# A change to a kernel

A Trainium2 kernel in raw Bass for eight cores. Each change is traced through the code before it is run; then its result is given, and at the end why.

## The inputs

From the reference program:

~~~python
kernel_name = 'mk_recurrent_d1_jaxref_r8_1c3831'
~~~

The reference program's inputs, by name, type and shape, before any split over the cores:

~~~text
L0_attn_x: float32 [32, 256, 128]
L0_attn_rel_pos: float32 [16, 256]
L0_attn_in_proj_w: float32 [384, 128]
L0_attn_in_proj_b: float32 [384]
L0_attn_out_w: float32 [128, 128]
L0_attn_out_b: float32 [128]
L0_attn_w1: float32 [512, 128]
L0_attn_b1: float32 [512]
L0_attn_w2: float32 [128, 512]
L0_attn_b2: float32 [128]
L0_attn_ln1_g: float32 [128]
L0_attn_ln1_b: float32 [128]
L0_attn_ln2_g: float32 [128]
L0_attn_ln2_b: float32 [128]
L0_ffn_W_r: float32 [128, 128]
L0_ffn_W_k: float32 [128, 128]
L0_ffn_W_v: float32 [128, 128]
L0_ffn_mu_r: float32 [128]
L0_ffn_mu_k: float32 [128]
~~~

## The kernel

This version passes the check below. Parts that the changes do not touch are left out, as marked.

~~~python
from contextlib import ExitStack
import numpy as np
import concourse.bass as bass
from concourse import mybir
CORES = 8
ALL_BATCHES, SEQ, EMB, HEADS = 32, 256, 128, 16
BATCHES = ALL_BATCHES // CORES
PAIRS = BATCHES // 2
LAST, LATE = BATCHES - 1, BATCHES - 2
HEAD_DIM = EMB // HEADS
TILE = 128
TT = SEQ // TILE
HIDDEN = 4 * EMB
FT = HIDDEN // TILE
EPS = 1e-5
BOTH_SCALE, BOTH_OFFSET = 1 + EPS, EPS * EPS
MASKED = -1e30
QSCALE = HEAD_DIM ** -0.5
HALF = HEADS // 2
GROUP = 4
ROWS = 32
GROUPS = HEADS // GROUP
ALL_GROUPS = BATCHES * GROUPS
SCORES = TILE + SEQ
UNITS = 3
SQUARE = 32
TURN_LAG = 1
VALUE_LAG = 2
CHAIN = 5
THIRD_BY_VECTOR = (1, 4, 8, 11, 12)
HELD = 4
WARM_PRODUCTS = 11
HOLD_PRODUCTS = 4
C_ID = 0
C_WQ = C_ID + EMB
C_WK_ATT = C_WQ + EMB
C_BQ = C_WK_ATT + EMB
C_BK = C_BQ + 1
# ... lines 39 to 42 left out
C_MR = C_L2 + 1
C_MK = C_MR + 1
C_BV = C_MK + 1
C_B1 = C_BV + 1
C_MASK = C_B1 + FT
C_MIX = C_MASK + GROUPS
C_WV_ATT = C_MIX
C_WR = C_WV_ATT + EMB
C_WK = C_WR + EMB
C_WV = C_WK + EMB
C_MLP = C_WV + EMB
C_WO = C_MLP
C_W1 = C_WO + EMB
C_W2 = C_W1 + HIDDEN
C_BO = C_W2 + HIDDEN
C_B2 = C_BO + EMB
C_ALL = C_B2 + EMB
F32 = mybir.dt.float32
BF16 = mybir.dt.bfloat16
ALU = mybir.AluOpType
ACT = mybir.ActivationFunctionType
def group_heads(grp):
    return [grp // 2 * HALF + 2 * j + grp % 2 for j in range(GROUP)]
def first_step(b):
    return (b + 1) * GROUPS - 1 + VALUE_LAG
def gated_block(nc, x, consts, rel_qk, out):
    with ExitStack() as ctx:
        def sb(name, shape, dt=F32):
            return ctx.enter_context(nc.sbuf_tensor(name, shape, dt))
        def sem(name):
            return ctx.enter_context(nc.semaphore(name))
# ... lines 74 to 86 left out
        xn0 = sb("xn0", [128, BATCHES, TT, EMB])
        xh = sb("xh", [128, 2, TT, EMB])
        xn0T = sb("xn0T", [128, BATCHES, SEQ + 1])
        xn1T = sb("xn1T", [128, BATCHES, SEQ])
        vst = sb("vst", [128, BATCHES, TT, HEADS, 32])
# ... lines 92 to 122 left out
        bank = {name: ctx.enter_context(nc.psum_tensor(name, [128, 512], F32))
                for name in ("psS0", "psS1", "psS2", "psS3", "psB0", "psB1", "psP", "psQ")}
        s_x = [sem(f"s_xin{b}") for b in range(BATCHES)]
        s_cqk, s_cmix, s_cmlp = sem("s_cqk"), sem("s_cmix"), sem("s_cmlp")
        s_relA = [sem(f"s_relA{grp}") for grp in range(GROUPS)]
        s_bq, s_fill, s_vfill, s_idle = sem("s_bq"), sem("s_fill"), sem("s_vfill"), sem("s_idle")
        s_stats, s_mv, s_lna, s_rstd = sem("s_stats"), sem("s_mv"), sem("s_lna"), sem("s_rstd")
        s_negmean, s_xh = sem("s_negmean"), sem("s_xh")
        s_xn0 = [sem(f"s_xnorm{b}") for b in range(BATCHES)]
        s_xhps, s_xn0ps, s_xn1T, s_xn0T = sem("s_xhps"), sem("s_xn0ps"), sem("s_xn1T"), sem("s_xn0T")
        s_qps, s_kaps, s_q = sem("s_qps"), sem("s_kaps"), sem("s_q")
        s_kT, s_first, s_km = sem("s_kT"), sem("s_first"), sem("s_km")
# ... lines 135 to 144 left out
        s_xb, s_x1, s_st2, s_mv2 = sem("s_xb"), sem("s_x1"), sem("s_st2"), sem("s_mv2")
        s_var2, s_ln2, s_mean2 = sem("s_var2"), sem("s_ln2"), sem("s_mean2")
        s_xh2, s_x1b = sem("s_xh2"), sem("s_x1b")
        s_x2Tps, s_xmT, s_upps = sem("s_x2Tps"), sem("s_xmT"), sem("s_upps")
        s_h, s_hv = sem("s_h"), sem("s_hv")
        s_dnps, s_gy, s_gated, s_base = sem("s_dnps"), sem("s_gy"), sem("s_gated"), sem("s_base")
        s_halves = sem("s_halves")
        s_yo = [sem(f"s_yo{b}") for b in range(BATCHES)]
        s_out = [sem(f"s_out{b}") for b in range(BATCHES)]
        def col(c):
            return cst[:, c:c + 1]
        def spread(c):
            return cst[:, c:c + EMB].unsqueeze(1).to_broadcast([128, TT, EMB])
        def thirds(g):
            by_vector = sum(done <= g for done in THIRD_BY_VECTOR)
            return (s_again2, by_vector) if g in THIRD_BY_VECTOR else (s_less2, g + 1 - by_vector)
        def fourths(g):
            return (s_last3, 1) if g == ALL_GROUPS - 1 else (s_less3, g + 1)
        def chains(s):
            return [(b, s - first_step(b)) for b in range(BATCHES) if -2 <= s - first_step(b) <= CHAIN]
        XH_BANK = ["psB0", "psQ", "psP", "psP"]
        XN0_BANK = ["psP", "psQ", "psP", "psP"]
        QK_BANK = [None, "psQ", "psB1", "psB1"]
        V_BANK = ["psP", "psP"]
        MIX_K_BANK = ["psP", "psP"]
        MIX_R_BANK = ["psQ", "psB1"]
        MIX_Y_BANK = ["psQ", "psB1"]
        BIAS_BANK = "psQ"
        ATTEND_BANK = ["psP", "psQ", "psP", "psS0"]
        MIDDLE_BANK = ["psP", "psP", "psP"]
        UP_BANK = [("psP", "psQ"), ("psP", "psQ"), ("psS1", "psS2")]
        DOWN_BANK = ["psP", "psP", "psP"]
        LAST_MIDDLE_BANK = ["psS3", "psB1"]
        LAST_UP_BANK = [("psS0", "psS1"), ("psS2", "psB0")]
        LAST_DOWN_BANK = ["psQ", "psS3"]
        def q_source(b):
            return bank["psQ" if b == 0 else QK_BANK[b]][:, 0:SEQ]
        def k_source(b):
            return bank["psB1"][:, 0:SEQ] if b == 0 else bank[QK_BANK[b]][:, SEQ:2 * SEQ]
        block = ctx.enter_context(nc.Block())
        @block.sync
        def _(sp):
            xv = x.rearrange("b (t p) e -> b p t e", p=TILE)
            ov = out.rearrange("b (t p) e -> b p t e", p=TILE)
            def load_x(b):
                sp.dma_start(xin[:, b], xv[b]).then_inc(s_x[b], 16)
            def load_rel(grp):
                rows = slice(grp * GROUP, (grp + 1) * GROUP)
                sp.dma_start(relA[:, rows], rel_qk[:, rows]).then_inc(s_relA[grp], 16)
            def store_out(b):
                sp.wait_ge(s_yo[b], 1)
                sp.dma_start(ov[b], yo[:, b % 2]).then_inc(s_out[b], 16)
            def store_half(b, t):
                sp.wait_ge(s_halves, t + 1)
                sp.dma_start(ov[b, :, t], yo[:, b % 2, t]).then_inc(s_out[b], 16)
            load_x(0)
            sp.dma_start(cst[:, 0:C_MIX], consts[:, 0:C_MIX]).then_inc(s_cqk, 16)
            load_x(1)
            load_rel(0)
            load_x(2)
            load_x(3)
            sp.dma_start(cst[:, C_MIX:C_MLP], consts[:, C_MIX:C_MLP]).then_inc(s_cmix, 16)
            for grp in range(1, GROUPS):
                load_rel(grp)
            sp.dma_start(cst[:, C_MLP:C_ALL], consts[:, C_MLP:C_ALL]).then_inc(s_cmlp, 16)
            for b in range(LAST):
                store_out(b)
            for t in range(TT):
                store_half(LAST, t)
            for b in range(BATCHES):
                sp.wait_ge(s_out[b], 16 * TT if b == LAST else 16)
        @block.gpsimd
        def _(pool):
            def power(b0, b1, n):
                pool.wait_ge(s_lna, n)
                nc.gpsimd.tensor_tensor(rstd[:, :, b0:b1], lna[:, :, b0:b1], neghalf[:, :, b0:b1],
                                        ALU.pow).then_inc(s_rstd, 1)
            def norm0(b):
                pool.wait_ge(s_rstd, min(b + 2, 4))
                pool.wait_ge(s_negmean, min(b + 1, 3))
                for t in range(TT):
                    ins = nc.gpsimd.tensor_scalar(xn0[:, b, t], xin[:, b, t], negmean[:, b, t:t + 1],
                                                  rstd[:, 0, b, t:t + 1], ALU.add, ALU.mult)
                ins.then_inc(s_xn0[b], 1)
            def keys_apart(b):
                first = 0 if b else 1
                pool.wait_ge(s_kT, b + 1)
                shape = [128, GROUPS - first, SEQ]
                nc.gpsimd.tensor_tensor(kM[:, b, first:GROUPS], kT[:, b].unsqueeze(1).to_broadcast(shape),
                                        cst[:, C_MASK + first:C_MASK + GROUPS].unsqueeze(2).to_broadcast(shape),
                                        ALU.mult).then_inc(s_km, 1)
            def differences(p):
                pool.wait_ge(s_xn0T, 2 * p + 2)
                if p:
                    pool.wait_ge(s_xk, p)
                    pool.wait_ge(s_xr, p)
                both = slice(2 * p, 2 * p + 2)
                nc.gpsimd.tensor_tensor(dx[:], xn0T[:, both, 1:SEQ + 1], xn0T[:, both, 0:SEQ],
                                        ALU.subtract).then_inc(s_dx, 1)
            def square(p):
                pool.wait_ge(s_krelu, p + 1)
                nc.gpsimd.tensor_tensor(krelu[:], krelu[:], krelu[:], ALU.mult).then_inc(s_kact, 1)
            def less_max(g, j0, j1, done):
                pool.wait_ge(s_max, GROUP * g + j1)
                for t, keys in enumerate((slice(0, TILE), slice(TILE, SCORES))):
                    rows = score[:, g % 2, j0:j1, keys]
                    top = negmax[:, GROUP * g + j0:GROUP * g + j1, t].unsqueeze(2).to_broadcast(list(rows.shape))
                    ins = nc.gpsimd.tensor_tensor(rows, top, rows, ALU.subtract)
                ins.then_inc(done, 1)
            def residual(b):
                pool.wait_ge(s_bo, 1)
                pool.wait_ge(s_xn0[b], 1)
                if b:
                    pool.wait_ge(s_x1, TT * b)
                bias = bo[:].unsqueeze(1).to_broadcast([128, TT, EMB])
                nc.gpsimd.tensor_tensor(xb[:], xn0[:, b], bias, ALU.add).then_inc(s_xb, 1)
            def power2(b):
                pool.wait_ge(s_var2, b + 1)
                nc.gpsimd.tensor_tensor(lnb[:, 1], lnb[:, 0], neghalf[:, 0, 0], ALU.pow).then_inc(s_ln2, 1)
            def norm2(b):
                nc.gpsimd.tensor_scalar(lnb[:, 2], mv2[:, :, 0], -1.0, 1.0, ALU.mult, ALU.mult).then_inc(s_mean2, 1)
                pool.wait_ge(s_ln2, b + 1)
                pool.wait_ge(s_mean2, b + 1)
                if b:
                    pool.wait_ge(s_x2Tps, b)
                for t in range(TT):
                    ins = nc.gpsimd.tensor_scalar(xh2[:, t], x1[:, b % 2, t], lnb[:, 2, t:t + 1],
                                                  lnb[:, 1, t:t + 1], ALU.add, ALU.mult)
                ins.then_inc(s_xh2, 1)
            def without_down(b):
                pool.wait_ge(s_cmlp, 16)
                pool.wait_ge(s_x1, TT * (b + 1))
                nc.gpsimd.tensor_tensor(x1b[:], x1[:, b % 2], spread(C_B2), ALU.add).then_inc(s_x1b, 1)
                pool.wait_ge(s_x1b, b + 1)
                pool.wait_ge(s_gate, b // 2 + 1)
                nc.gpsimd.tensor_tensor(gated[:], x1b[:], gate[:, b].rearrange("p (t e) -> p t e", t=TT),
                                        ALU.mult).then_inc(s_gated, 1)
                pool.wait_ge(s_gated, b + 1)
                nc.gpsimd.tensor_tensor(base[:, b % 2], gated[:], xin[:, b], ALU.add).then_inc(s_base, 1)
            def finish(b):
                pool.wait_ge(s_gy, b + 1)
                pool.wait_ge(s_base, b + 1)
                if b >= 2:
                    pool.wait_ge(s_out[b - 2], 16)
                nc.gpsimd.tensor_tensor(yo[:, b % 2], gy[:], base[:, b % 2], ALU.add).then_inc(s_yo[b], 1)
            nc.gpsimd.memset(neghalf[:], -0.5).then_inc(s_fill, 1)
            nc.gpsimd.memset(xn0T[:, :, 0:1], 0.0).then_inc(s_fill, 1)
            nc.gpsimd.memset(vst[:, 1:BATCHES], 0.0).then_inc(s_fill, 1)
            pool.wait_ge(s_fill, 3)
            pool.wait_ge(s_vfill, 1)
            for i in (1, 0):
                pool.wait_ge(s_lna, 1)
                nc.gpsimd.tensor_tensor(rstd[:, i, 0], lna[:, i, 0], neghalf[:, i, 0], ALU.pow).then_inc(s_rstd, 1)
            for gg in range(2):
                column = vst[:].rearrange("p s t (m g) w -> p (s t m) g w", g=2)[:, :, gg, 16 + 8 * gg:17 + 8 * gg]
                nc.gpsimd.memset(column, 1.0).then_inc(s_fill, 1)
            power(1, 2, 2)
            norm0(1)
            pool.wait_ge(s_cqk, 16)
            keys_apart(0)
            for s in range(ALL_GROUPS):
                if s in (6, 10):
                    keys_apart(s // GROUPS + 1)
                if s in (7, 11):
                    power2(s // GROUPS - 1)
                    norm2(s // GROUPS - 1)
                if s < ALL_GROUPS - 1:
                    less_max(s, 0, 2, s_less01)
                else:
                    less_max(s, 0, 1, s_less01)
                    less_max(s, 3, 4, s_last3)
                if s == 0:
                    power(2, BATCHES, 3)
                if s == 1:
                    norm0(2)
                    norm0(3)
                if s == 2:
                    differences(0)
                    keys_apart(1)
                if s == 5:
                    square(0)
                if s == 7:
                    differences(1)
                if s == 8:
                    without_down(0)
                if s == 11:
                    square(1)
                if s == 12:
                    without_down(1)
                    finish(0)
                if s == 14:
                    finish(1)
                if s in (5, 9, 13):
                    residual(s // GROUPS - 1)
            power2(LATE)
            norm2(LATE)
            residual(LAST)
            without_down(LATE)
            power2(LAST)
            pool.wait_ge(s_xh2, LAST + TT)
            without_down(LAST)
            finish(LATE)
        @block.scalar
        def _(act):
            def turned(b):
                act.wait_ge(s_xhps, b + 1)
                if b:
                    act.wait_ge(s_xn0ps, b + 1)
                nc.scalar.activation(xn1T[:, b], bank[XH_BANK[b]][:, 0:SEQ], ACT.Identity, scale=col(C_G1),
                                     bias=col(C_L1)).then_inc(s_xn1T, 1)
            def turned0(b):
                act.wait_ge(s_fill, 2)
                act.wait_ge(s_xn0ps, b + 1)
                nc.scalar.activation(xn0T[:, b, 1:SEQ + 1], bank[XN0_BANK[b]][:, SEQ:2 * SEQ],
                                     ACT.Copy).then_inc(s_xn0T, 1)
            def queries(b):
                act.wait_ge(s_qps, b + 1)
                if b:
                    act.wait_ge(s_kaps, b + 1)
                nc.scalar.activation(qT[:, b], q_source(b), ACT.Identity, scale=QSCALE, bias=bqs[:]).then_inc(s_q, 1)
            def keys(b):
                nc.scalar.activation(kT[:, b], k_source(b), ACT.Identity, bias=col(C_BK)).then_inc(s_kT, 1)
            def values(p):
                act.wait_ge(s_vps, p + 1)
                dst = vst[:, 2 * p:2 * p + 2].rearrange("p s t h w -> p (s t h w)")
                dst = bass.AP(dst.tensor, dst.offset,
                              [list(dst.ap[0]), [64, 2 * TT * HEADS // 2], [32 + HEAD_DIM, 2], [1, HEAD_DIM]])
                nc.scalar.activation(dst, bank[V_BANK[p]][:].rearrange("p (m g w) -> p m g w", g=2, w=HEAD_DIM),
                                     ACT.Copy).then_inc(s_v, 1)
            def relu_k(p):
                act.wait_ge(s_kps, p + 1)
                if p:
                    act.wait_ge(s_yps, p)
                nc.scalar.activation(krelu[:], bank[MIX_K_BANK[p]][:], ACT.Relu, scale=0.5).then_inc(s_krelu, 1)
            def tanh_r(p):
                act.wait_ge(s_rps, p + 1)
                nc.scalar.activation(thr[:, p], bank[MIX_R_BANK[p]][:], ACT.Tanh, scale=0.5).then_inc(s_thr, 1)
            def tanh_y(p):
                act.wait_ge(s_y2, p + 1)
                if p:
                    act.wait_ge(s_gate, p)
                nc.scalar.activation(thy[:], thr[:, p], ACT.Tanh).then_inc(s_thy, 1)
            def less_max(g, j, done):
                n = GROUP * g + j
                act.wait_ge(s_max, n + 1)
                for t, keys in enumerate((slice(0, TILE), slice(TILE, SCORES))):
                    rows = score[:, g % 2, j, keys]
                    ins = nc.scalar.activation(rows, rows, ACT.Identity, scale=-1.0, bias=negmax[:, n, t:t + 1])
                ins.then_inc(done, 1)
            def exponentiate(g, i):
                act.wait_ge(s_turned, UNITS * g + i + 1)
                if g >= HELD:
                    act.wait_ge(s_pv, g // 2 - 1)
                nc.scalar.activation(prob[:, g % HELD, i], bank[f"psB{i % 2}"][:], ACT.Exp).then_inc(s_prob, 1)
            def take_middle(b):
                act.wait_ge(s_x2Tps, b + 1)
                if b:
                    act.wait_ge(s_upps, 2 * b)
                nc.scalar.activation(xmT[:], bank[MIDDLE_BANK[b]][:, 0:SEQ], ACT.Identity, scale=col(C_G2),
                                     bias=col(C_L2)).then_inc(s_xmT, 1)
            def hidden(b, i):
                act.wait_ge(s_upps, 2 * b + i + 1)
                if b:
                    act.wait_ge(s_dnps, b)
                ps = bank[UP_BANK[b][i]]
                for j in range(2):
                    k = 2 * i + j
                    ins = nc.scalar.activation(hT[:, k], ps[:, j * SEQ:(j + 1) * SEQ], ACT.Relu, bias=col(C_B1 + k))
                ins.then_inc(s_h, 1)
            act.wait_ge(s_fill, 1)
            nc.scalar.activation(warm[:], neghalf[:, 0, 0, 0:1], ACT.Exp)
            act.wait_ge(s_cqk, 16)
            turned(0)
            act.wait_ge(s_bq, 1)
            queries(0)
            act.wait_ge(s_kaps, 1)
            act.wait_ge(s_first, 1)
            keys(0)
            for s in range(ALL_GROUPS):
                g = s - TURN_LAG
                if s == 0:
                    turned0(0)
                    turned(1)
                    turned0(1)
                if s == 4:
                    turned(3)
                    turned0(3)
                if s == 5:
                    tanh_r(0)
                if s == 6:
                    queries(2)
                    keys(2)
                if s == 8:
                    take_middle(0)
                if s == 9:
                    hidden(0, 1)
                if s == 10:
                    queries(3)
                    keys(3)
                if s == 12:
                    tanh_r(1)
                    take_middle(1)
                if s == 13:
                    hidden(1, 1)
                if g >= 0:
                    exponentiate(g, 0)
                    if s == 10:
                        relu_k(1)
                    exponentiate(g, 1)
# ... lines 454 to 458 left out
                if s == 14:
                    tanh_y(1)
                if s == ALL_GROUPS - 1:
                    less_max(s, 1, s_last1)
                if s not in THIRD_BY_VECTOR:
                    less_max(s, 2, s_less2)
                if s == 1:
                    act.wait_ge(s_fill, 5)
                    values(0)
                if s == 4:
                    relu_k(0)
                if s == 8:
                    hidden(0, 0)
                if s == 12:
                    hidden(1, 0)
                if g >= 0 and s % 2 == 0:
                    exponentiate(g, 2)
                if s < ALL_GROUPS - 1:
                    less_max(s, 3, s_less3)
                if s % 2 == 1:
                    exponentiate(g, 2)
                if s == 2:
                    turned(2)
                    turned0(2)
                if s == 5:
                    values(1)
            for i in range(UNITS):
                exponentiate(ALL_GROUPS - 1, i)
            take_middle(LATE)
            hidden(LATE, 0)
            hidden(LATE, 1)
            act.wait_ge(s_upps, 2 * LAST)
            for t in range(TT):
                act.wait_ge(s_x2Tps, LAST + t + 1)
                nc.scalar.activation(xmT[:, t * TILE:(t + 1) * TILE], bank[LAST_MIDDLE_BANK[t]][:, 0:TILE], ACT.Identity,
                                     scale=col(C_G2), bias=col(C_L2)).then_inc(s_xmT, 1)
            act.wait_ge(s_dnps, LAST)
            for t in range(TT):
                act.wait_ge(s_upps, 2 * LAST + 2 * t + 1)
                for k in range(2):
                    ins = nc.scalar.activation(hT[:, k, t * TILE:(t + 1) * TILE],
                                               bank[LAST_UP_BANK[t][0]][:, k * TILE:(k + 1) * TILE], ACT.Relu,
                                               bias=col(C_B1 + k))
                ins.then_inc(s_h, 1)
        @block.vector
        def _(dve):
            def token_stats(b):
                dve.wait_ge(s_x[b], 16)
                for t in range(TT):
                    ins = nc.vector.bn_stats(stats[:, b, t], xin[:, b, t])
                ins.then_inc(s_stats, 1)
            def token_means(b):
                dve.wait_ge(s_stats, b + 1)
                for t in range(TT):
                    ins = nc.vector.bn_aggr(mv[:, b, t], stats[:, b, t])
                ins.then_inc(s_mv, 1)
            def norm_args(b0, b1):
                dve.wait_ge(s_mv, b1)
                v = mv[:, b0:b1, :, 1]
                nc.vector.tensor_scalar(lna[:, 1, b0:b1], v, BOTH_SCALE, BOTH_OFFSET, ALU.mult, ALU.add)
                nc.vector.tensor_scalar(lna[:, 0, b0:b1], v, EPS, None, ALU.add).then_inc(s_lna, 1)
                nc.vector.tensor_scalar(negmean[:, b0:b1], mv[:, b0:b1, :, 0], -1.0, None,
                                        ALU.mult).then_inc(s_negmean, 1)
            def norm1(b):
                if b >= 2:
                    dve.wait_ge(s_xhps, b - 1)
                for t in range(TT):
                    ins = nc.vector.tensor_scalar(xh[:, b % 2, t], xin[:, b, t], mv[:, b, t, 0:1],
                                                  rstd[:, 1, b, t:t + 1], ALU.subtract, ALU.mult)
                ins.then_inc(s_xh, 1)
            def first_keys(g0, g1):
                dve.wait_ge(s_kaps, 1)
                shape = [128, g1 - g0, SEQ]
                nc.vector.scalar_tensor_tensor(out=kM[:, 0, g0:g1], in0=k_source(0).unsqueeze(1).to_broadcast(shape),
                                               scalar=col(C_BK),
                                               in1=cst[:, C_MASK + g0:C_MASK + g1].unsqueeze(2).to_broadcast(shape),
                                               op0=ALU.add, op1=ALU.mult).then_inc(s_first, 1)
            def mix(p, dst, c, done, used):
                both = slice(2 * p, 2 * p + 2)
                dve.wait_ge(s_dx, p + 1)
                if p:
                    dve.wait_ge(used, p)
                nc.vector.scalar_tensor_tensor(out=dst[:], in0=dx[:], scalar=col(c), in1=xn0T[:, both, 0:SEQ],
                                               op0=ALU.mult, op1=ALU.add).then_inc(done, 1)
            def product(p):
                dve.wait_ge(s_yps, p + 1)
                dve.wait_ge(s_thr, p + 1)
                nc.vector.scalar_tensor_tensor(out=thr[:, p], in0=thr[:, p], scalar=1.0, in1=bank[MIX_Y_BANK[p]][:],
                                               op0=ALU.add, op1=ALU.mult).then_inc(s_y2, 1)
            def gates(p):
                dve.wait_ge(s_thy, p + 1)
                nc.vector.scalar_tensor_tensor(out=gate[:, 2 * p:2 * p + 2].rearrange("p b n -> p (b n)"), in0=thy[:],
                                               scalar=1.0, in1=thr[:, p], op0=ALU.add, op1=ALU.mult).then_inc(s_gate, 1)
# ... lines 552 to 564 left out
            def less_max(g, j, done):
                n = GROUP * g + j
                dve.wait_ge(s_max, n + 1)
                for t, keys in enumerate((slice(0, TILE), slice(TILE, SCORES))):
                    ins = nc.vector.scalar_tensor_tensor(
                        out=score[:, g % 2, j, keys], in0=bank[f"psS{j}"][:, keys], scalar=negmax[:, n, t:t + 1],
                        in1=relA[:, n % HEADS, SEQ - (t + 1) * TILE:SEQ], op0=ALU.add, op1=ALU.add)
                ins.then_inc(done, 1)
            def turn_heads(b, u):
                dve.wait_ge(s_pv, 2 * b + u + 1)
                nc.vector.transpose(heads[:, u].rearrange("p n i g w -> p (n i g w)"),
                                    bank["psQ"][:, 0:SEQ]).then_inc(s_heads, 1)
            def normalise(b, u):
                dve.wait_ge(s_heads, 2 * b + u + 1)
                nc.vector.reciprocal(rsum[:, u], heads[:, u, :, 1, :, 0]).then_inc(s_rsum, 1)
                dve.wait_ge(s_rsum, 2 * b + u + 1)
                nc.vector.tensor_tensor(
                    on[:, :, u], heads[:, u, :, 0],
                    rsum[:, u].unsqueeze(3).to_broadcast([128, SEQ // SQUARE, 2, HEAD_DIM]), ALU.mult).then_inc(s_on, 1)
            def turn_back(b):
                dve.wait_ge(s_on, 2 * b + 2)
                if b:
                    dve.wait_ge(s_attps, b)
                nc.vector.transpose(onT[:], on[:].rearrange("p n u g w -> p (n u g w)")).then_inc(s_onT, 1)
            def add_biases():
                dve.wait_ge(s_bvps, 1)
                nc.vector.tensor_tensor(bo[:], bank[BIAS_BANK][:, 0:EMB], cst[:, C_BO:C_BO + EMB],
                                        ALU.add).then_inc(s_bo, 1)
            def middle_stats(b):
# ... lines 594 to 597 left out
                for t in range(TT):
                    nc.vector.tensor_tensor(x1[:, b % 2, t], bank[ATTEND_BANK[b]][:, t * EMB:(t + 1) * EMB],
                                            xb[:, t], ALU.add).then_inc(s_x1, 1)
                for t in range(TT):
# ... lines 602 to 611 left out
            def last_norm2():
                dve.wait_ge(s_ln2, BATCHES)
                dve.wait_ge(s_x2Tps, LAST)
                for t in range(TT):
                    nc.vector.tensor_scalar(xh2[:, t], x1[:, LAST % 2, t], mv2[:, t, 0:1], lnb[:, 1, t:t + 1],
                                            ALU.subtract, ALU.mult).then_inc(s_xh2, 1)
            def gate_down(b):
                dve.wait_ge(s_dnps, b + 1)
                dve.wait_ge(s_gate, b // 2 + 1)
                if b:
                    dve.wait_ge(s_yo[b - 1], 1)
                ps = bank[DOWN_BANK[b]]
                nc.vector.tensor_tensor(gy[:], ps[:, 0:SEQ].rearrange("p (t e) -> p t e", t=TT),
                                        gate[:, b].rearrange("p (t e) -> p t e", t=TT), ALU.mult).then_inc(s_gy, 1)
# ... lines 626 to 630 left out
            dve.wait_ge(s_rstd, 1)
            norm1(0)
            dve.wait_ge(s_cqk, 16)
            nc.vector.tensor_scalar(bqs[:], col(C_BQ), QSCALE, None, ALU.mult).then_inc(s_bq, 1)
# ... lines 635 to 638 left out
            for t in range(TT):
                ins = nc.vector.tensor_scalar(xn0[:, 0, t], xin[:, 0, t], mv[:, 0, t, 0:1], rstd[:, 0, 0, t:t + 1],
                                              ALU.subtract, ALU.mult)
            ins.then_inc(s_xn0[0], 1)
            first_keys(0, 1)
            dve.wait_ge(s_rstd, 3)
            norm1(1)
            for s in range(ALL_GROUPS):
                for j in range(GROUP):
                    row_max(s * GROUP + j)
                if s in THIRD_BY_VECTOR:
                    less_max(s, 2, s_again2)
                if s == ALL_GROUPS - 1:
                    middle_stats(LATE)
                for b, at in chains(s):
                    if at == -2:
                        turn_heads(b, 0)
                        normalise(b, 0)
                    if at == 0:
                        turn_heads(b, 1)
                        normalise(b, 1)
                        turn_back(b)
                    if at == 1 and b < LATE:
                        middle_stats(b)
                if s == 10:
                    gate_down(0)
                if s == 13:
                    gate_down(1)
                if s == 0:
                    for b in range(2, BATCHES):
                        token_stats(b)
                    for b in range(2, BATCHES):
                        token_means(b)
                    norm_args(2, BATCHES)
                if s == 1:
                    dve.wait_ge(s_rstd, 4)
                    norm1(2)
                if s == 2:
                    add_biases()
                    norm1(3)
                if s == 3:
                    mix(0, xkT, C_MK, s_xk, s_kps)
                    mix(0, xrT, C_MR, s_xr, s_rps)
                if s == 6:
                    product(0)
                if s == 8:
                    gates(0)
                    mix(1, xkT, C_MK, s_xk, s_kps)
                if s == 9:
                    mix(1, xrT, C_MR, s_xr, s_rps)
                if s == 12:
                    product(1)
                if s == 15:
                    gates(1)
            turn_heads(LAST, 1)
            normalise(LAST, 1)
            turn_back(LAST)
            middle_stats(LAST)
            last_norm2()
            gate_down(LATE)
            dve.wait_ge(s_dnps, LAST)
            for t in range(TT):
                dve.wait_ge(s_upps, 2 * LAST + 2 * t + 2)
                for k in range(2, FT):
                    ins = nc.vector.tensor_scalar(hT[:, k, t * TILE:(t + 1) * TILE],
                                                  bank[LAST_UP_BANK[t][1]][:, (k - 2) * TILE:(k - 1) * TILE],
                                                  col(C_B1 + k), 0.0, ALU.add, ALU.max)
                ins.then_inc(s_hv, 1)
# ... lines 707 to 709 left out
            for t in range(TT):
                dve.wait_ge(s_dnps, LAST + t + 1)
                nc.vector.tensor_tensor(gy[:, t], bank[LAST_DOWN_BANK[t]][:, 0:EMB],
                                        gate[:, LAST, t * EMB:(t + 1) * EMB], ALU.mult).then_inc(s_gy, 1)
                dve.wait_ge(s_gy, LAST + t + 1)
                nc.vector.tensor_tensor(yo[:, LAST % 2, t], gy[:, t], base[:, LAST % 2, t],
                                        ALU.add).then_inc(s_halves, 1)
        @block.tensor
        def _(pe):
            released = {}
            def claim(name, *by):
                for done, value in released.get(name, ()):
                    pe.wait_ge(done, value)
                released[name] = by
                return bank[name]
            def turn(dst, src):
                return nc.tensor.transpose(dst, src, ident)
            def weights(c, n=EMB):
                return cst[:, c:c + n]
            def keep_warm(n):
                for _ in range(n):
                    nc.tensor.matmul(bank["psS3"][:], idle[:, 0:128], idle[:], start=True, stop=True)
            def turn_normed(b):
                if b:
                    ps = claim(XH_BANK[b], (s_xn1T, b + 1), (s_xn0T, b + 1))
                else:
                    ps = claim(XH_BANK[b], (s_xn1T, b + 1))
                pe.wait_ge(s_xh, b + 1)
                for t in range(TT):
                    ins = turn(ps[:, t * TILE:(t + 1) * TILE], xh[:, b % 2, t])
                ins.then_inc(s_xhps, 1)
            def turn_normed0(b):
                ps = bank[XN0_BANK[b]] if b else claim(XN0_BANK[b], (s_xn0T, 1))
                pe.wait_ge(s_xn0[b], 1)
                for t in range(TT):
                    ins = turn(ps[:, SEQ + t * TILE:SEQ + (t + 1) * TILE], xn0[:, b, t])
                ins.then_inc(s_xn0ps, 1)
            def project_qk(b):
                if b == 0:
                    claim("psQ", (s_q, 1))
                    claim("psB1", (s_first, 1), (s_kT, 1))
                else:
                    claim(QK_BANK[b], (s_q, b + 1), (s_kT, b + 1))
                pe.wait_ge(s_xn1T, b + 1)
                nc.tensor.matmul(k_source(b), weights(C_WK_ATT), xn1T[:, b], start=True, stop=True).then_inc(s_kaps, 1)
                nc.tensor.matmul(q_source(b), weights(C_WQ), xn1T[:, b], start=True, stop=True).then_inc(s_qps, 1)
            def project_v(p):
                ps = claim(V_BANK[p], (s_v, p + 1))
                pe.wait_ge(s_cmix, 16)
                pe.wait_ge(s_xn1T, 2 * p + 2)
                for n in range(2 * TT):
                    b, t = 2 * p + n // TT, n % TT
                    ins = nc.tensor.matmul(ps[:, n * EMB:(n + 1) * EMB], xn1T[:, b, t * TILE:(t + 1) * TILE],
                                           weights(C_WV_ATT), start=True, stop=True)
                ins.then_inc(s_vps, 1)
            def mix_k(p):
                ps = claim(MIX_K_BANK[p], (s_krelu, p + 1))
                pe.wait_ge(s_xk, p + 1)
                nc.tensor.matmul(ps[:], weights(C_WK), xkT[:], start=True, stop=True).then_inc(s_kps, 1)
            def mix_r(p):
                ps = claim(MIX_R_BANK[p], (s_thr, p + 1))
                pe.wait_ge(s_xr, p + 1)
                for n in range(2 * TT):
                    ins = nc.tensor.matmul(ps[:, n * EMB:(n + 1) * EMB],
                                           xrT[:, n // TT, n % TT * TILE:(n % TT + 1) * TILE], weights(C_WR),
                                           start=True, stop=True)
                ins.then_inc(s_rps, 1)
            def mix_y(p):
                ps = claim(MIX_Y_BANK[p], (s_y2, p + 1))
                pe.wait_ge(s_kact, p + 1)
                for n in range(2 * TT):
                    ins = nc.tensor.matmul(ps[:, n * EMB:(n + 1) * EMB], krelu[:, n * TILE:(n + 1) * TILE],
                                           weights(C_WV), start=True, stop=True)
                ins.then_inc(s_yps, 1)
            def scores(g):
# ... lines 785 to 793 left out
                for j in range(GROUP):
                    rows = slice(ROWS * j, ROWS * (j + 1))
                    if j == 2 and g in THIRD_BY_VECTOR:
                        ps = claim("psS2", thirds(g))
                    else:
                        ps = claim(f"psS{j}", (s_max, GROUP * g + j + 1))
                    nc.tensor.matmul(ps[:, 0:TILE], qT[rows, b, 0:TILE], kM[rows, b, grp, 0:TILE], start=True, stop=True)
                for j in range(GROUP):
                    rows = slice(ROWS * j, ROWS * (j + 1))
                    nc.tensor.matmul(bank[f"psS{j}"][:, TILE:SCORES], qT[rows, b, TILE:SEQ], kM[rows, b, grp, :],
                                     start=True, stop=True).then_inc(s_sps, 1)
            def turn_scores(g, i):
                ps = claim(f"psB{i % 2}", (s_prob, UNITS * g + i + 1))
                if i == 0:
                    pe.wait_ge(s_less01, g + 1)
                    if g == ALL_GROUPS - 1:
                        pe.wait_ge(s_last1, 1)
                if i == 1:
                    for done, value in (thirds(g), fourths(g)):
                        pe.wait_ge(done, value)
                for n in range(GROUP):
                    if i == 2:
                        rows = score[:, g % 2, n, SEQ:SCORES]
                    else:
                        rows = score[:, g % 2, 2 * i + n // 2, n % 2 * TILE:(n % 2 + 1) * TILE]
                    ins = turn(ps[:, n * TILE:(n + 1) * TILE], rows)
                ins.then_inc(s_turned, 1)
            def weigh_values(p):
                b, u = p // 2, p % 2
                ps = claim("psQ", (s_heads, p + 1))
                if u == 0:
                    pe.wait_ge(s_v, b // 2 + 1)
                for gg in range(2):
                    g = 2 * p + gg
                    pe.wait_ge(s_prob, UNITS * (g + 1))
                    for kt in range(TT):
                        for j in range(GROUP):
                            w = vst[:, b, kt, group_heads(g % GROUPS)[j], :]
                            if kt == 0:
                                o = ps[ROWS * j:ROWS * (j + 1), 0:SEQ]
                                pr = prob[:, g % HELD, j // 2, (j % 2) * SEQ:(j % 2 + 1) * SEQ]
                            else:
                                o = ps[ROWS * j:ROWS * (j + 1), TILE:SEQ]
                                pr = prob[:, g % HELD, 2, j * TILE:(j + 1) * TILE]
                            ins = nc.tensor.matmul(o, w, pr, start=(gg == 0 and kt == 0),
                                                   stop=(gg == 1 and kt == 1), skip_group_check=True)
                ins.then_inc(s_pv, 1)
            def weigh_bias():
                ps = claim(BIAS_BANK, (s_bo, 1))
                pe.wait_ge(s_cmlp, 16)
                nc.tensor.matmul(ps[:, 0:EMB], col(C_BV).to_broadcast([128, TILE]), weights(C_WO), start=True,
                                 stop=True).then_inc(s_bvps, 1)
            def attend(b):
                ps = claim(ATTEND_BANK[b], (s_x1, TT * (b + 1)))
                pe.wait_ge(s_onT, b + 1)
                pe.wait_ge(s_cmlp, 16)
                for t in range(TT):
                    ins = nc.tensor.matmul(ps[:, t * EMB:(t + 1) * EMB], onT[:, t * TILE:(t + 1) * TILE],
                                           weights(C_WO), start=True, stop=True)
                ins.then_inc(s_attps, 1)
            def turn_middle(b):
                ps = claim(MIDDLE_BANK[b], (s_xmT, b + 1))
                pe.wait_ge(s_xh2, b + 1)
                for t in range(TT):
                    ins = turn(ps[:, t * TILE:(t + 1) * TILE], xh2[:, t])
                ins.then_inc(s_x2Tps, 1)
            def up(b, i):
                ps = claim(UP_BANK[b][i], (s_h, 2 * b + i + 1))
                pe.wait_ge(s_xmT, b + 1)
                for j in range(2):
                    ins = nc.tensor.matmul(ps[:, j * SEQ:(j + 1) * SEQ], weights(C_W1 + (2 * i + j) * TILE), xmT[:],
                                           start=True, stop=True)
                ins.then_inc(s_upps, 1)
            def down_half(b, t):
                ps = claim(DOWN_BANK[b], (s_gy, b + 1)) if t == 0 else bank[DOWN_BANK[b]]
                for k in range(FT):
                    if k % 2 == 0:
                        pe.wait_ge(s_h, 2 * b + k // 2 + 1)
                    ins = nc.tensor.matmul(ps[:, t * EMB:(t + 1) * EMB], hT[:, k, t * TILE:(t + 1) * TILE],
                                           weights(C_W2 + k * EMB), start=(k == 0), stop=(k == FT - 1))
                if t == TT - 1:
                    ins.then_inc(s_dnps, 1)
            def last_turn(t):
                ps = claim(LAST_MIDDLE_BANK[t], (s_xmT, LAST + t + 1))
                pe.wait_ge(s_xh2, LAST + t + 1)
                turn(ps[:, 0:TILE], xh2[:, t]).then_inc(s_x2Tps, 1)
            def last_up(t, i):
                ps = claim(LAST_UP_BANK[t][i])
                pe.wait_ge(s_xmT, LAST + t + 1)
                for k in range(2):
                    ins = nc.tensor.matmul(ps[:, k * TILE:(k + 1) * TILE], weights(C_W1 + (2 * i + k) * TILE),
                                           xmT[:, t * TILE:(t + 1) * TILE], start=True, stop=True)
                ins.then_inc(s_upps, 1)
            def last_down(t):
                ps = claim(LAST_DOWN_BANK[t])
                for k in range(FT):
                    if k == 0:
                        pe.wait_ge(s_h, 2 * LAST + t + 1)
                    if k == 2:
                        pe.wait_ge(s_hv, t + 1)
                    ins = nc.tensor.matmul(ps[:, 0:EMB], hT[:, k, t * TILE:(t + 1) * TILE], weights(C_W2 + k * EMB),
                                           start=(k == 0), stop=(k == FT - 1))
                ins.then_inc(s_dnps, 1)
            pe.wait_ge(s_idle, 1)
            keep_warm(WARM_PRODUCTS)
            pe.wait_ge(s_cqk, 16)
            turn_normed(0)
            project_qk(0)
            for s in range(ALL_GROUPS):
                scores(s)
                if s >= TURN_LAG:
                    turn_scores(s - TURN_LAG, 0)
                    turn_scores(s - TURN_LAG, 1)
                if s % 2 == 1 and s >= 3:
                    weigh_values((s - 3) // 2)
                    turn_scores(s - TURN_LAG, 2)
                if s == 0:
                    turn_normed0(0)
                    turn_normed(1)
                    turn_normed0(1)
                    project_qk(1)
                if s == 1:
                    project_v(0)
                if s in (2, 3):
                    turn_normed(s)
                    turn_normed0(s)
                if s == 4:
                    mix_k(0)
                if s == 5:
                    project_v(1)
                if s in (6, 10, 14):
                    attend(s // GROUPS - 1)
                if s in (7, 11):
                    turn_middle(s // GROUPS - 1)
                if s in (8, 12):
                    up(s // GROUPS - 2, 0)
                if s == 9:
                    mix_k(1)
                if s == 1 or s % 2 == 0 and s:
                    turn_scores(s - TURN_LAG, 2)
                if s == 2:
                    weigh_bias()
                if s == 4:
                    mix_r(0)
                if s == 5:
                    project_qk(2)
                if s == 6:
                    mix_y(0)
                if s in (8, 12):
                    up(s // GROUPS - 2, 1)
                if s == 9:
                    project_qk(3)
                if s == 10:
                    down_half(0, 0)
                    down_half(0, 1)
                if s == 13:
                    down_half(1, 0)
                    down_half(1, 1)
                if s == 11:
                    mix_r(1)
                if s == 12:
                    mix_y(1)
            g = ALL_GROUPS - 1
            for i in range(UNITS):
                turn_scores(g, i)
            turn_middle(LATE)
# ... lines 960 to 973 left out
def kernel(**inputs):
# ... lines 975 to 977 left out
    def t(w):
        return np.ascontiguousarray(w.T)
    def row(v):
        return np.tile(v[None, :], (128, 1))
    def column(v):
        return v[:, None]
    by_tile = np.array([group_heads(grp) for grp in range(GROUPS)])
    order = (by_tile.T[:, :, None] * HEAD_DIM + np.arange(HEAD_DIM)).reshape(-1)
    mask = (np.arange(EMB)[:, None] // HEAD_DIM % GROUPS == np.arange(GROUPS)[None, :]).astype(np.float32)
    w_q, w_k, w_v = a["L0_attn_in_proj_w"].reshape(3, EMB, EMB)
    b_q, b_k, b_v = a["L0_attn_in_proj_b"].reshape(3, EMB)
    turned = np.arange(EMB).reshape(2, GROUP, 2, HEAD_DIM).transpose(1, 0, 2, 3).reshape(-1)
    w2 = t(a["L0_attn_w2"]).reshape(FT, TILE, EMB).transpose(1, 0, 2).reshape(TILE, HIDDEN)
    consts = np.ascontiguousarray(np.concatenate([
        np.eye(128, dtype=np.float32), t(w_q[order]), t(w_k[order]), column(b_q[order]), column(b_k[order]),
        column(a["L0_attn_ln1_g"]), column(a["L0_attn_ln1_b"]), column(a["L0_attn_ln2_g"]),
        column(a["L0_attn_ln2_b"]), column(a["L0_ffn_mu_r"]), column(a["L0_ffn_mu_k"]), column(b_v[turned]),
        t(a["L0_attn_b1"].reshape(FT, TILE)), mask,
        t(w_v), t(a["L0_ffn_W_r"]), t(a["L0_ffn_W_k"]), t(a["L0_ffn_W_v"]),
        t(a["L0_attn_out_w"])[turned], t(a["L0_attn_w1"]), w2, row(a["L0_attn_out_b"]), row(a["L0_attn_b2"])], axis=1))
    rel = np.concatenate([np.full((HEADS, TILE), MASKED, np.float32), a["L0_attn_rel_pos"][:, :SEQ]], axis=1)
    i, j = np.arange(TILE)[:, None], np.arange(SEQ)[None, :]
# ... lines 1000 to 1003 left out
    args = [nc.dram_tensor("in_x", (BATCHES, SEQ, EMB), F32, kind="ExternalInput").ap()]
    args += [nc.dram_tensor(name, v.shape, F32, kind="ExternalInput").ap() for name, v in shared.items()]
    args.append(nc.dram_tensor("out_0", (BATCHES, SEQ, EMB), F32, kind="ExternalOutput").ap())
    gated_block(nc, *args)
    r = _run(nc, [{"in_x": x[c * BATCHES:(c + 1) * BATCHES], **shared} for c in range(CORES)],
             core_ids=list(range(CORES)))
    return np.concatenate([r.results[c]["out_0"] for c in range(CORES)], axis=0)
~~~

## The check

Each version is built for the chip and then run in the instruction-level simulator with its race detector on. The run must end, and the outputs must be finite and agree with the reference within bounds. A version can fail by a data race, a semaphore race, a deadlock, NaN or inf, wrong values, a read of memory that it has not written, or a refusal by the build. The simulator fills memory that was never written with NaN and refuses most reads of bytes that still belong to an earlier tile.

## Change 1, to the kernel above

~~~diff
--- before.py
+++ after.py
@@ -163,7 +163,7 @@
         def chains(s):
             return [(b, s - first_step(b)) for b in range(BATCHES) if -2 <= s - first_step(b) <= CHAIN]
         XH_BANK = ["psB0", "psQ", "psP", "psP"]
-        XN0_BANK = ["psP", "psQ", "psP", "psP"]
+        XN0_BANK = ["psP", "psP", "psP", "psP"]
         QK_BANK = [None, "psQ", "psB1", "psB1"]
         V_BANK = ["psP", "psP"]
         MIX_K_BANK = ["psP", "psP"]
@@ -177,6 +177,8 @@
         LAST_MIDDLE_BANK = ["psS3", "psB1"]
         LAST_UP_BANK = [("psS0", "psS1"), ("psS2", "psB0")]
         LAST_DOWN_BANK = ["psQ", "psS3"]
+        def xn0_cols(b):
+            return slice(0, SEQ) if b == 1 else slice(SEQ, 2 * SEQ)
         def q_source(b):
             return bank["psQ" if b == 0 else QK_BANK[b]][:, 0:SEQ]
         def k_source(b):
@@ -314,12 +316,13 @@
                     less_max(s, 0, 1, s_less01)
                     less_max(s, 3, 4, s_last3)
                 if s == 0:
+                    differences(0)
+                if s == 1:
                     power(2, BATCHES, 3)
-                if s == 1:
+                if s == 2:
                     norm0(2)
                     norm0(3)
-                if s == 2:
-                    differences(0)
+                if s == 3:
                     keys_apart(1)
                 if s == 5:
                     square(0)
@@ -348,14 +351,14 @@
         def _(act):
             def turned(b):
                 act.wait_ge(s_xhps, b + 1)
-                if b:
+                if b >= 2:
                     act.wait_ge(s_xn0ps, b + 1)
                 nc.scalar.activation(xn1T[:, b], bank[XH_BANK[b]][:, 0:SEQ], ACT.Identity, scale=col(C_G1),
                                      bias=col(C_L1)).then_inc(s_xn1T, 1)
             def turned0(b):
                 act.wait_ge(s_fill, 2)
                 act.wait_ge(s_xn0ps, b + 1)
-                nc.scalar.activation(xn0T[:, b, 1:SEQ + 1], bank[XN0_BANK[b]][:, SEQ:2 * SEQ],
+                nc.scalar.activation(xn0T[:, b, 1:SEQ + 1], bank[XN0_BANK[b]][:, xn0_cols(b)],
                                      ACT.Copy).then_inc(s_xn0T, 1)
             def queries(b):
                 act.wait_ge(s_qps, b + 1)
@@ -423,13 +426,12 @@
             for s in range(ALL_GROUPS):
                 g = s - TURN_LAG
                 if s == 0:
+                    turned(1)
                     turned0(0)
-                    turned(1)
                     turned0(1)
-                if s == 4:
+                if s == 5:
                     turned(3)
                     turned0(3)
-                if s == 5:
                     tanh_r(0)
                 if s == 6:
                     queries(2)
@@ -477,7 +479,7 @@
                     less_max(s, 3, s_less3)
                 if s % 2 == 1:
                     exponentiate(g, 2)
-                if s == 2:
+                if s == 3:
                     turned(2)
                     turned0(2)
                 if s == 5:
@@ -664,21 +666,20 @@
                     gate_down(0)
                 if s == 13:
                     gate_down(1)
-                if s == 0:
+                if s == 1:
                     for b in range(2, BATCHES):
                         token_stats(b)
                     for b in range(2, BATCHES):
                         token_means(b)
                     norm_args(2, BATCHES)
-                if s == 1:
+                if s == 2:
                     dve.wait_ge(s_rstd, 4)
                     norm1(2)
-                if s == 2:
-                    add_biases()
-                    norm1(3)
                 if s == 3:
                     mix(0, xkT, C_MK, s_xk, s_kps)
+                    norm1(3)
                     mix(0, xrT, C_MR, s_xr, s_rps)
+                    add_biases()
                 if s == 6:
                     product(0)
                 if s == 8:
@@ -730,7 +731,7 @@
                 for _ in range(n):
                     nc.tensor.matmul(bank["psS3"][:], idle[:, 0:128], idle[:], start=True, stop=True)
             def turn_normed(b):
-                if b:
+                if b >= 2:
                     ps = claim(XH_BANK[b], (s_xn1T, b + 1), (s_xn0T, b + 1))
                 else:
                     ps = claim(XH_BANK[b], (s_xn1T, b + 1))
@@ -739,10 +740,10 @@
                     ins = turn(ps[:, t * TILE:(t + 1) * TILE], xh[:, b % 2, t])
                 ins.then_inc(s_xhps, 1)
             def turn_normed0(b):
-                ps = bank[XN0_BANK[b]] if b else claim(XN0_BANK[b], (s_xn0T, 1))
+                ps = bank[XN0_BANK[b]] if b else claim(XN0_BANK[b], (s_xn0T, 2))
                 pe.wait_ge(s_xn0[b], 1)
                 for t in range(TT):
-                    ins = turn(ps[:, SEQ + t * TILE:SEQ + (t + 1) * TILE], xn0[:, b, t])
+                    ins = turn(ps[:, xn0_cols(b)][:, t * TILE:(t + 1) * TILE], xn0[:, b, t])
                 ins.then_inc(s_xn0ps, 1)
             def project_qk(b):
                 if b == 0:
@@ -908,15 +909,12 @@
                     weigh_values((s - 3) // 2)
                     turn_scores(s - TURN_LAG, 2)
                 if s == 0:
+                    turn_normed(1)
                     turn_normed0(0)
-                    turn_normed(1)
                     turn_normed0(1)
                     project_qk(1)
                 if s == 1:
                     project_v(0)
-                if s in (2, 3):
-                    turn_normed(s)
-                    turn_normed0(s)
                 if s == 4:
                     mix_k(0)
                 if s == 5:
@@ -931,10 +929,13 @@
                     mix_k(1)
                 if s == 1 or s % 2 == 0 and s:
                     turn_scores(s - TURN_LAG, 2)
-                if s == 2:
+                if s == 3:
                     weigh_bias()
                 if s == 4:
                     mix_r(0)
+                if s in (3, 4):
+                    turn_normed(s - 1)
+                    turn_normed0(s - 1)
                 if s == 5:
                     project_qk(2)
                 if s == 6:
~~~

### Trace

1. Diff, hunk by hunk.
 - `XN0_BANK[1]`: "psQ" to "psP".
 - `xn0_cols`: b == 1 uses columns 0:256, the others 256:512.
 - Pool: `differences(0)` to s 0, `power(2, BATCHES, 3)` to s 1, `norm0(2)`, `norm0(3)` to s 2, `keys_apart(1)` to s 3 (s_dx, s_rstd, s_xn0, s_km).
 - Act `turned`: the s_xn0ps wait now only for b >= 2. `turned0` reads `xn0_cols(b)`.
 - Act order: `turned(1)` ahead of `turned0(0)`; `turned(3)`, `turned0(3)` to s 5; `turned(2)`, `turned0(2)` to the end of s 3.
 - Vector: stats of batches 2, 3 to s 1, `norm1(2)` to s 2, `norm1(3)` and `add_biases` to s 3.
 - Tensor: `turn_normed` claim with two releases only for b >= 2; `turn_normed0(0)` claims psP with (s_xn0T, 2); `turn_normed(1)` comes first at s 0; batches 2, 3 move to s 3, 4; `weigh_bias` to s 3.

2. psP at s 0. PE issues `turn_normed(1)` into psQ, `turn_normed0(0)` into psP 256:512, then `turn_normed0(1)` into psP 0:256. The last takes the branch `ps = bank[XN0_BANK[b]] if b else claim(...)`, so it makes no claim; its only wait is `pe.wait_ge(s_xn0[b], 1)`, met by Pool's `norm0(1)` before the loop. Act runs `turned(1)`, then `turned0(0)` with `act.wait_ge(s_xn0ps, b + 1)`, which is s_xn0ps >= 1, and reads psP 256:512. Can that read overlap the transposes of batch 1? s_xn0ps reaches 1 when the second transpose of batch 0 completes. From there PE may run two transposes into psP 0:256 over 128 partitions while Act reads psP over 128 partitions. The bytes are disjoint, the bank and all four quadrants are the same.

3. Is there an indirect order? PE to Act: `turned0(0)` would have to wait for s_xn0ps 2; it waits for 1, and `s_fill` comes from Pool. `turned(1)`, earlier on Act, waits for s_xhps 2, which precedes both transposes on PE. Act to PE: `turn_normed0(1)` would need s_xn0T 1, but it waits only for s_xn0[1], and Pool's path to `norm0(1)` uses s_rstd and s_negmean, neither of them incremented by batch-0 reading on Act. The claim (s_xn0T, 2) on psP is consumed by the next claimer, `project_v(0)` at s 1, not by `turn_normed0(1)`. Nothing orders the pair.

4. Does the Trainium skill make this a fault with disjoint columns? Its PSUM page says that a TensorE write and a ScalarE read of one bank and quadrant at once raise a collision, whichever columns they touch, and that guarding must go by bank and quadrant. Before the change batch 0 sat in psP and batch 1 in psQ; within psQ `turned(1)` waited for s_xn0ps 2 so that both transposes had finished. The new layout lost that protection: only the wait in `turned(1)` was dropped (rightly, since psQ is no longer shared), and no matching wait reached `turned0(0)`.

5. psQ for batch 1. `turn_normed(1)` claims psQ, waits (s_q, 1), releases (s_xn1T, 2); `project_qk(1)` claims psQ and waits for it. `turned(1)` reads after s_xhps 2, and no other PE write to psQ falls between. This sharing is ordered.

6. Later psP users. `project_v(0)` waits s_xn0T 2, so both reads of xn0 are over. `turn_normed(2)` at s 3 waits s_v 1; `turned(2)` waits s_xn0ps 3, after both writes. `mix_k(0)` at s 4 waits s_xn1T 3 and s_xn0T 3, supplied at the end of Act's s 3. `turn_normed(3)` at s 4 waits s_krelu 1, from `relu_k(0)` in Act's s 4. `project_v(1)` at s 5 waits 4 and 4, from the start of Act's s 5. No cycle appears.

7. psQ around the bias. At s 3 PE runs `weigh_values(0)`, claiming psQ with (s_heads, 1), then `turn_scores(2, 2)`, then `weigh_bias`, which waits s_heads 1. Could Vector block first in `add_biases` on s_bvps? `chains(3)` gives b 0 at -2, since `first_step(0)` is 5, so `turn_heads(0, 0)` precedes `add_biases` in Vector's s 3. `mix_r(0)` at s 4 waits s_bo 1, and `weigh_values(1)` at s 5 waits s_thr 1 from `tanh_r(0)` at the head of Act's s 5, whose preceding `turned(3)` needs PE's s 4 only. The chain runs forward.

8. Pool and Vector order. `differences(0)` at s 0 waits s_xn0T 2, supplied by Act's s 0, which needs only PE's s 0 and `norm0(1)`. It reads xn0T 0:2; column 0 is covered by the s_fill 3 wait. `power(2, BATCHES, 3)` waits s_lna 3 from Vector's s 1; `norm1(2)` at Vector's s 2 waits s_rstd 4: two from the i loop, one from `power(1, 2, 2)`, one from this power. `norm0(2)` waits 4 and s_negmean 3, also made at Vector's s 1. `norm1(3)` overwrites xh slot 1 after s_xhps 2, so the old slot has been read. `keys_apart(1)` at s 3 waits s_kT 2; the Act call of `keys(1)` lies in left-out lines, and its place is not judged.

9. Columns. `xn0_cols(1)` on both sides is 0:256, and batch 0 keeps 256:512, so the data each read takes is right. `first_mm` on transposes clears bits, not data, so batch 0's values survive batch 1's transposes. No wrong value follows from the column choice alone.

10. Weighing. The moved waits and the slots close with forward chains. The one opening is psP at s 0: PE's `turn_normed0(1)` against Act's `turned0(0)`, same bank and quadrants, unordered on any schedule and likely adjacent in time because both become ready at s_xn0ps 1. The forecast is a PSUM bank conflict reported as a race, before any later stage matters.

Verdict before the run: it fails with a data race (chance of passing: 7 in 100).

### Result

The version failed with a data race.

~~~text
PsumBankConflict: PSUM bank conflict (core 0): Activation READ(psP) and the earlier PE WRITE(psP) both use PSUM bank 6, partitions 0-31, and nothing orders them: the earlier instruction is PE instruction #29 and engine Activation is only synchronized with PE instructions through #27.
Prior Instruction I-1120 :  PE Matmult out=[dt.float32@psP_set+128:[[512, 128], [1, 128]]] in=[dt.float32@cst_set:[[2321, 128], [1, 128]], dt.float32@xn0_set+384:[[1024, 128], [1, 128]]] start_tensor_calc=True stop_tensor_calc=True is_transpose=True tile_size=(128, 128) tile_position=(0, 0)  update:S[s_xn0ps]++1
Current Instruction I-276 : ACT Activation wait:S[s_xn0ps]>=1 out=[dt.float32@xn0T_set+1:[[1028, 128], [1, 256]]] in=[dt.float32@psP_set+256:[[512, 128], [1, 256]], 0, 1, 0] func=ActivationFunctionType.Copy  update:S[s_xn0T]++1
~~~

## Trying a fix

Steps 2 to 4 found this fault. PE #29 is `turn_normed0(1)`'s second transpose (`xn0_set+384`); I-276 is `turned0(0)`, whose wait for s_xn0ps 1 covers PE only through #27. `turned0(0)` must wait for 2; delaying the write for its read would contradict the shared (s_xn0T, 2) release.

~~~diff
--- before.py
+++ after.py
@@ -358,5 +358,5 @@
             def turned0(b):
                 act.wait_ge(s_fill, 2)
-                act.wait_ge(s_xn0ps, b + 1)
+                act.wait_ge(s_xn0ps, max(b + 1, 2))
                 nc.scalar.activation(xn0T[:, b, 1:SEQ + 1], bank[XN0_BANK[b]][:, xn0_cols(b)],
                                      ACT.Copy).then_inc(s_xn0T, 1)
~~~

The count 2 is posted by the last transpose of batch 1, so both reads of psP follow both writes; batches 2 and 3 keep counts 3 and 4. The new wait could deadlock only if `norm0(1)` or `turn_normed0(1)` needed `turned0(0)`, and neither does. `project_v(0)` already waits for s_xn0T 2. What remains is a hidden fault among the moved stages or the left-out lines. Chance of passing: 87 in 100.

The patched version passed the check.

The pass confirms that the count of 2 orders `turned0(0)` behind both batches' transposes, with nothing hidden behind the fault in the simulator; the patched version was not run on a chip. The patch cures the fault and gives up the overlap of that read with batch 1's transposes. "would contradict the shared (s_xn0T, 2) release" is false: `turn_normed0(1)` could wait for `s_xn0T` 1 instead, and `project_v(0)` would still wait for 2.

## Why change 1 failed

The deciding rule is in the Trainium skill's PSUM page and in the message: engines are kept apart by bank and quadrant, not by address, so disjoint columns do not help. In the passing kernel batch 1's transposes went to psQ, and psP had no second writer while `turned0(0)` read it. On a chip the skill page has such an overlap raise `PSUM_COLLISION` and mostly return wrong data to the reader. How often the timing would meet it is not run.

The trace in hindsight. The forecast was right, by the right cause: steps 2 and 3 find the unordered pair and step 4 applies the bank and quadrant rule.

Step 4, "only the wait in `turned(1)` was dropped", is false: the claim in `turn_normed(1)` lost its release `(s_xn0T, b + 1)` too. Step 10, "both become ready at s_xn0ps 1", is false: the transposes wait for `s_xn0[1]`; only the read waits for `s_xn0ps`.

Step 8 left `keys(1)` open because its call is in left-out lines. The patched version keeps all the moved stages and passes, which settles for the check that the other moves closed in steps 5 to 9 are sound. No second fault was named.

To carry over. When two transposed batches are packed into disjoint columns of one PSUM bank, check that each read by another engine is ordered against every write into the same bank and quadrants, the write of the other batch's columns included. Either order serves: the read may wait for that write, or the write may wait for the read.
